# A change to a kernel

A Trainium2 kernel in Tile for eight cores. Each change is traced through the code before it is run; then its result is given, and at the end why.

## The inputs

From the reference program:

~~~python
kernel_name = 'mk_decoder_preln_d1_seqx_r4_6eade0'
~~~

The reference program's inputs, by name, type and shape, before any split over the cores:

~~~text
x: bfloat16 [8, 256, 256]
ctx_768: bfloat16 [8, 77, 192]
L0_attn_w_qkv: bfloat16 [768, 256]
L0_attn_w_proj: bfloat16 [256, 256]
L0_attn_b_proj: bfloat16 [256]
L0_attn_q_gamma: bfloat16 [16]
L0_attn_q_beta: bfloat16 [16]
L0_attn_k_gamma: bfloat16 [16]
L0_attn_k_beta: bfloat16 [16]
L0_xattn_Wq: bfloat16 [256, 256]
L0_xattn_bq: bfloat16 [256]
L0_xattn_Wk: bfloat16 [192, 256]
L0_xattn_bk: bfloat16 [256]
L0_xattn_Wv: bfloat16 [192, 256]
L0_xattn_bv: bfloat16 [256]
L0_xattn_W1: bfloat16 [256, 512]
L0_xattn_b1: bfloat16 [512]
L0_xattn_W2: bfloat16 [512, 256]
L0_xattn_b2: bfloat16 [256]
L0_ffn_wg: bfloat16 [8, 256]
L0_ffn_w1: bfloat16 [8, 512, 256]
L0_ffn_w3: bfloat16 [8, 512, 256]
L0_ffn_w2: bfloat16 [8, 256, 512]
~~~

## The kernel

This version passes the check below. Parts that the changes do not touch are left out, as marked.

~~~python
import numpy as np
import ml_dtypes
import concourse.bass as bass
from concourse import mybir
F32 = mybir.dt.float32
F16 = mybir.dt.float16
BF16 = mybir.dt.bfloat16
U16 = mybir.dt.uint16
U32 = mybir.dt.uint32
ACT = mybir.ActivationFunctionType
ALU = mybir.AluOpType
AX = mybir.AxisListType
RG = [list(range(8))]
def input_shard_spec():
    b3 = (("core_a", "core_b", "hbm"), None, None)
    return {
        "x": b3,
        "ctx_768": b3,
        "L0_ffn_w1": b3,
        "L0_ffn_w3": b3,
        "L0_ffn_w2": b3,
    }
def _consts():
    bf = ml_dtypes.bfloat16
    ident = np.eye(128, dtype=np.float32)
# ... lines 26 to 32 left out
    cosT = np.tile(np.cos(emb).T, (8, 1))
    sgn = np.where(np.arange(128) % 16 < 8, -1.0, 1.0)[:, None]
    sinT = np.tile(np.sin(emb).T, (8, 1)) * sgn
    def raw(a, dt):
        return np.ascontiguousarray(a.astype(dt)).view(np.uint16)
    c1 = np.concatenate([raw(ident, np.float16), raw(cmat, bf), raw(cmat @ swap, bf),
                         raw(ident, bf), raw(blk / 16.0, bf)], 1)
# ... lines 40 to 42 left out
    cf = np.concatenate([cf, np.tile(np.arange(8, dtype=np.float32), (128, 1))], 1)
    c2 = np.concatenate([raw(cf, np.float32), raw(cosT, np.float16), raw(sinT, np.float16)], 1)
    return c1, c2
def kernel(tc, ins, outs):
    nc = tc.nc
    V, S, P, G = nc.vector, nc.scalar, nc.tensor, nc.gpsimd
    out = outs[0]
    c1_np, c2_np = _consts()
    c1_d = nc.inline_tensor(c1_np, name="c1")
    c2_d = nc.inline_tensor(c2_np, name="c2")
    with tc.sbuf_pool(name="sb", bufs=1) as sb, \
            tc.sbuf_pool(name="wk", bufs=3) as wk, \
# ... lines 55 to 59 left out
        def T(shape, dt, name):
            return sb.tile(shape, dt, name=name)
        def W(shape, dt, name, bufs=None):
            return wk.tile(shape, dt, name=name, **({"bufs": bufs} if bufs else {}))
        def PA(dt=F32, n=512):
            return pa.tile([128, n], dt, name="pa_t")
        def PB(dt=F32, n=512, b=0):
            return (pb0, pb1, pb2)[b].tile([128, n], dt, name=f"pb{b}_t")
        x_sb = T([128, 2, 256], BF16, "x_sb")
        wqkv = T([128, 6, 256], BF16, "wqkv")
        c1 = T([128, 640], U16, "c1")
        c2 = T([128, 536], U16, "c2")
        vrow = T([14, 144], BF16, "vrow")
        w1n = T([128, 4, 256], BF16, "w1n")
# ... lines 74 to 78 left out
        wpj = T([128, 2, 256], BF16, "wpj")
        wqx = T([128, 2, 256], BF16, "wqx")
        wg_n = T([8, 256], BF16, "wg_n")
        W1 = T([128, 2, 512], BF16, "W1")
        W2 = T([128, 4, 256], BF16, "W2")
        bpj = T([128, 256], BF16, "bpj")
        b2b = T([128, 256], BF16, "b2b")
        wq_src = ins["L0_attn_w_qkv"][:, :].rearrange("(j p) c -> p j c", p=128)
        warm = T([128, 512], BF16, "warm")
        epsv = T([128, 3], F32, "epsv")
# ... lines 89 to 92 left out
        eps5, eps6, mhalf = epsv[:, 0:1], epsv[:, 1:2], epsv[:, 2:3]
        nc.sync.dma_start(out=x_sb[:], in_=ins["x"][0].rearrange("(t p) c -> p t c", p=128))
        S.dma_start(out=c1[:], in_=c1_d[:, :])
        nc.sync.dma_start(out=wqkv[:, 0:4, :], in_=wq_src[:, 0:4, :])
        for i, n in ((0, "q_gamma"), (2, "k_gamma"), (1, "q_beta"), (3, "k_beta")):
            src = ins["L0_attn_" + n][:]
            (nc.sync if i % 2 == 0 else G).dma_start(
                out=vrow[i:i + 1, :].rearrange("o (r d) -> o r d", r=9),
                in_=src.unsqueeze(0).unsqueeze(0).to_broadcast([1, 9, 16]))
        S.preload_act_table_set("natural_log_exp_and_others")
        nc.sync.dma_start(out=c2[:], in_=c2_d[:, :])
        nc.sync.dma_start(out=w1n[:], in_=ins["L0_ffn_w1"][0].rearrange("(t p) c -> p t c", p=128))
        nc.sync.dma_start(out=wqkv[:, 4:6, :], in_=wq_src[:, 4:6, :])
        nc.sync.dma_start(out=wpj[:], in_=ins["L0_attn_w_proj"][:].rearrange("(t p) c -> p t c", p=128))
        nc.sync.dma_start(out=w3n[:], in_=ins["L0_ffn_w3"][0].rearrange("(t p) c -> p t c", p=128))
        nc.sync.dma_start(out=ctx[:], in_=ins["ctx_768"][0])
        nc.sync.dma_start(out=wkx[:], in_=ins["L0_xattn_Wk"][:].rearrange("(t p) c -> p t c", p=96))
        nc.sync.dma_start(out=wvx[:], in_=ins["L0_xattn_Wv"][:].rearrange("(t p) c -> p t c", p=96))
        nc.sync.dma_start(out=vrow[4:6, 0:128], in_=ins["L0_xattn_bq"][:].rearrange("(j p) -> j p", p=128))
        nc.sync.dma_start(out=vrow[6:8, 0:128], in_=ins["L0_xattn_bk"][:].rearrange("(j p) -> j p", p=128))
        nc.sync.dma_start(out=vrow[8:10, 0:128], in_=ins["L0_xattn_bv"][:].rearrange("(j p) -> j p", p=128))
        nc.sync.dma_start(out=vrow[10:14, 0:128], in_=ins["L0_xattn_b1"][:].rearrange("(j p) -> j p", p=128))
        nc.sync.dma_start(out=w2n[:], in_=ins["L0_ffn_w2"][0].rearrange("(t p) c -> p t c", p=128))
        nc.sync.dma_start(out=bpj[:], in_=ins["L0_attn_b_proj"][:].unsqueeze(0).to_broadcast([128, 256]))
        nc.sync.dma_start(out=wqx[:], in_=ins["L0_xattn_Wq"][:].rearrange("(t p) c -> p t c", p=128))
        nc.sync.dma_start(out=W1[:], in_=ins["L0_xattn_W1"][:].rearrange("(t p) c -> p t c", p=128))
        nc.sync.dma_start(out=W2[:], in_=ins["L0_xattn_W2"][:].rearrange("(t p) c -> p t c", p=128))
        nc.sync.dma_start(out=b2b[:], in_=ins["L0_xattn_b2"][:].unsqueeze(0).to_broadcast([128, 256]))
        nc.sync.dma_start(out=wg_n[:], in_=ins["L0_ffn_wg"][:, :])
        pwarm = pf.tile([128, 512], F32, name="pwarm")
        def fill(k, n=256):
            for _ in range(k):
                P.matmul(pwarm[:, 0:n], lhsT=warm[:, 0:128], rhs=warm[:, 0:n], start=True, stop=True)
        fill(7, 512)
        idh = c1[:, 0:128].bitcast(F16)
        ccs = c1[:, 128:384].bitcast(BF16)
        idb = c1[:, 384:512].bitcast(BF16)
        bd = c1[:, 512:640].bitcast(BF16)
        cf = c2[:, 0:24].bitcast(F32)
        cosT = c2[:, 24:280].bitcast(F16)
        sinT = c2[:, 280:536].bitcast(F16)
        mE, mO = cf[:, 0:1], cf[:, 1:2]
        iota8 = cf[:, 4:12]
        vaug = T([128, 2, 16, 17], F16, "vaug")
        v2aug = T([77, 16, 17], F16, "v2aug")
        G.memset(vaug[:, :, :, 16:17], 1.0)
        G.memset(v2aug[:, :, 16:17], 1.0)
        D = {}
        nodes = {}
        LAG = 4.0
        NB = {"a": 4, 0: 1, 1: 1, 2: 1}
        def N(name, eng, dur, fn, deps=(), al=(), at=0.0, bias=0.0):
            assert name not in nodes, name
            nodes[name] = dict(eng=eng, dur=dur, fn=fn, deps=list(deps), al=list(al), at=at, bias=bias, n=len(nodes))
        xnT = T([128, 2, 256], F16, "xnT")
        mv1 = T([128, 2, 2], F32, "mv1")
# ... lines 149 to 152 left out
        for t in range(2):
            N(("st", t), "V", .335, lambda t=t: V.bn_stats(st1[:, t, :], x_sb[:, t, :]), at=11.02)
            N(("ag", t), "V", .075, lambda t=t: V.bn_aggr(mv1[:, t, :], st1[:, t, :]), [("st", t)])
            N(("ln1", t), "S", .188, lambda t=t: S.activation(lv1[:, t:t + 1], mv1[:, t, 1:2], ACT.Ln, bias=eps5),
              [("ag", t)])
            N(("ex1", t), "S", .1, lambda t=t: S.activation(rs1[:, t:t + 1], lv1[:, t:t + 1], ACT.Exp, scale=-0.5),
              [("ln1", t)])
            N(("xn1", t), "V", .256, lambda t=t: V.tensor_scalar(
                xn1[t][:], x_sb[:, t, :], mv1[:, t, 0:1], rs1[:, t:t + 1], ALU.subtract, ALU.mult), [("ex1", t)])
            def tr1(t=t):
                pt = D["xnp", t] = PB(F16, 256, t)
                for c in range(2):
                    P.transpose(pt[:, c * 128:(c + 1) * 128], xn1[t][:, c * 128:(c + 1) * 128], idh)
            N(("tr1", t), "P", .12, tr1, [("xn1", t)], al=[(t, [("xc", t)])], at=12.1)
            N(("xc", t), "V", .2, lambda t=t: V.tensor_copy(
                xnT[:, :, t * 128:(t + 1) * 128], D["xnp", t][:].rearrange("p (c t) -> p c t", c=2)), [("tr1", t)])
        wqkT = T([128, 2, 4, 256], F16, "wqkT")
        def wqk(jj, c):
            ps = D["wqk", jj, c] = PA()
            for n_, j in enumerate((jj, jj + 2)):
                P.matmul(ps[:, n_ * 256:(n_ + 1) * 256], lhsT=wqkv[:, j, c * 128:(c + 1) * 128], rhs=ccs,
                         start=True, stop=True)
        def wqk_ev(jj, c, eng):
            (S.copy if eng == "S" else V.tensor_copy)(
                wqkT[:, c, jj::2, :], D["wqk", jj, c][:].rearrange("p (n f) -> p n f", n=2))
        for jj in range(2):
            for c in range(2):
                N(("wqk", jj, c), "P", .23, lambda jj=jj, c=c: wqk(jj, c), at=12.48, al=[("a", [("wev", jj, c)])])
                N(("wev", jj, c), "S", .478, lambda jj=jj, c=c: wqk_ev(jj, c, "S"), [("wqk", jj, c)])
        vec = T([128, 18], F32, "vec")
# ... lines 183 to 185 left out
        def vecs():
            pvv = D["pvv"] = PB(BF16, 32, 2)
            P.transpose(pvv[:, 0:4], vrow[0:4, 0:128], idb[0:4, 0:4])
            P.transpose(pvv[:, 14:18], vrow[0:4, 8:136], idb[0:4, 0:4])
        def vecs_ev():
            V.tensor_copy(vec[:, 0:4], D["pvv"][:, 0:4])
            V.tensor_copy(vec[:, 14:18], D["pvv"][:, 14:18])
# ... lines 193 to 207 left out
        QEO = [T([128, 2, 2, 128], F16, f"qeo{j}") for j in range(2)]
        KT = [T([128, 512], F16, f"qr{j}") for j in range(2)]
        def qk_mm(j, n_):
            ps = PA()
            D["qk" if n_ == 0 else "qs", j] = ps
            for s_ in range(2):
                for c in range(2):
                    P.matmul(ps[:, s_ * 256:(s_ + 1) * 256],
                             lhsT=wqkT[:, c, s_ * 2 + j, n_ * 128:(n_ + 1) * 128], rhs=xnT[:, c, :],
                             start=(c == 0), stop=(c == 1))
        def q_sq(j):
            sq = D["sq", j] = W([128, 512], BF16, "sq")
            S.square(sq[:], D["qk", j][:])
        def q_var(j):
            var = D["var", j] = PB(b=j)
            P.matmul(var[:], lhsT=bd, rhs=D["sq", j][:], start=True, stop=True)
        def q_ln(j):
            lv = D["lv", j] = W([128, 512], F32, "lv")
            S.activation(lv[:], D["var", j][:], ACT.Ln, bias=eps6)
        def q_ex(j):
            rs = D["rs", j] = W([128, 512], F16, "rsq")
            S.activation(rs[:], D["lv", j][:], ACT.Exp, scale=-0.5)
        def q_b(j):
            qb = D["qb", j] = W([128, 512], F16, "qb")
            V.tensor_tensor(qb[:], D["qs", j][:], sg_[:].rearrange("p s q -> p (s q)"), ALU.mult)
        def q_a(j):
            qa = D["qa", j] = W([128, 512], F16, "qa")
            V.tensor_tensor(qa[:], D["qk", j][:], cg[:].rearrange("p s q -> p (s q)"), ALU.mult)
        def q_c(j):
            qc = D["qc", j] = W([128, 512], F16, "qc")
            V.tensor_tensor(qc[:], D["qa", j][:], D["qb", j][:], ALU.add)
        def q_d(j):
            qd = D["qd", j] = W([128, 512], F16, "qd")
            V.tensor_tensor(qd[:], D["qc", j][:], D["rs", j][:], ALU.mult)
        def q_r(j):
            V.tensor_tensor(KT[j][:], D["qd", j][:], bt[:].rearrange("p s q -> p (s q)"), ALU.add)
        def q_eo(j, eo):
            qrv = KT[j][:, 0:256].rearrange("p (t q) -> p t q", t=2)
            V.tensor_scalar(QEO[j][:, :, eo, :], qrv, (mE, mO)[eo], None, ALU.mult)
# ... lines 247 to 276 left out
        def own_ev(i, hf):
            o = hf * 512
            (S.copy if i == 0 else V.tensor_copy)(own[i][:, o:o + 512], D["own", i][:, o:o + 512])
        cc_box = []
        def bcast(i):
            if i == 0:
                cm = tc.collective(replica_groups=RG, shared_outs=[a[:] for a in allw], sems=3)
                cc_box.append(cm)
                cc_box.append(cm.__enter__())
            cc = cc_box[1]
            D["inc", i] = cc.remote_dma_broadcast_einops(allw[i][:], own[i][:], remote_sem=cc.sems[i],
                                                         repeat="R p f -> S p R f")
            if i == 2:
                for k in range(3):
                    cc.wait_inc(cc.sems[k], D["inc", k], acquire=[allw[k][:]])
                cc_box[0].__exit__(None, None, None)
# ... lines 293 to 302 left out
        def wv_T():
            pv = D["pv"] = PB(BF16, 512, 2)
            for c in range(2):
                for j in range(2):
                    P.transpose(pv[:, c * 256 + j * 128:c * 256 + (j + 1) * 128],
                                wqkv[:, 4 + j, c * 128:(c + 1) * 128], idb)
        def v_mm():
            pvt = D["v"] = PB(b=1)
            for t in range(2):
                for c in range(2):
                    P.matmul(pvt[:, t * 256:(t + 1) * 256], lhsT=xnT[:, c, t * 128:(t + 1) * 128], rhs=wvT[:, c, :],
                             start=(c == 0), stop=(c == 1))
# ... lines 315 to 320 left out
        PTs = [T([128, 2, 4, 2, 2, 128], BF16, f"PT{t}") for t in range(2)]
        def sscore(t, j, gp):
            scs = D["sc", t, j, gp] = [PA(), PA()]
            for kt in range(2):
                for gi in range(2):
                    g = gp * 2 + gi
                    P.matmul(scs[gi][:, kt * 256:(kt + 1) * 256],
                             lhsT=KT[j][32 * g:32 * g + 32, 256 + kt * 128:256 + (kt + 1) * 128],
                             rhs=QEO[j][32 * g:32 * g + 32, t, :, :], start=True, stop=True)
        def sexp(t, j, g):
            S.activation(PTs[t][:, j, g, :, :, :],
                         D["sc", t, j, g // 2][g % 2][:].rearrange("p (a b q) -> p a b q", a=2, b=2),
                         ACT.Exp, scale=0.25)
        SE, SC = [], []
# ... lines 335 to 346 left out
        yT = T([96, 2, 77], BF16, "yT")
        k2 = T([128, 2, 2, 77], F16, "k2")
        xb = T([128, 2, 256], F32, "xb")
        kb = T([128, 2, 2], F32, "kb")
        def vecs2():
            pvv2 = D["pvv2"] = PB(BF16, 32, 2)
            P.transpose(pvv2[:, 0:14], vrow[:, 0:128], idb[0:14, 0:14])
        def kb_prep():
            for eo, m in enumerate((mE, mO)):
                G.tensor_tensor(kb[:, :, eo], vec[:, 6:8], m.to_broadcast([128, 2]), ALU.mult)
        def wp_T():
            pw = D["wp"] = PB(BF16, 512, 1)
            for c in range(2):
                for j in range(2):
                    P.transpose(pw[:, c * 256 + j * 128:c * 256 + (j + 1) * 128],
                                wpj[:, j, c * 128:(c + 1) * 128], idb)
        def wg_T():
            pw = D["wg"] = PB(BF16, 512, 2)
            for c in range(2):
                P.transpose(pw[:, c * 8:c * 8 + 8], wg_n[:, c * 128:(c + 1) * 128], idb[0:8, 0:8])
        def y_T():
            pw = D["yp"] = PB(BF16, 512, 2)
            for c in range(2):
                P.transpose(pw[0:96, c * 80:c * 80 + 77], ctx[:, c * 96:(c + 1) * 96], idb[0:77, 0:77])
        def k2_mm():
            pk = D["pk"] = PB(b=2)
            for c in range(2):
                for t in range(2):
                    P.matmul(pk[:, c * 128:c * 128 + 77], lhsT=wkx[:, t, c * 128:(c + 1) * 128], rhs=yT[:, t, :],
                             start=(t == 0), stop=(t == 1))
        def k2_ev(eo):
            V.scalar_tensor_tensor(k2[:, :, eo, :], D["pk"][:, 0:256].rearrange("p (c f) -> p c f", c=2)[:, :, 0:77],
                                   (mE, mO)[eo], kb[:, :, eo].unsqueeze(2).to_broadcast([128, 2, 77]),
                                   ALU.mult, ALU.add)
        def v2_mm():
            pv2 = D["pv2"] = PB(b=2)
            for t in range(2):
                P.matmul(pv2[0:77, 0:256], lhsT=yT[:, t, :], rhs=wvx[:, t, :], start=(t == 0), stop=(t == 1))
        for t in range(2):
            N(("xb", t), "G", .623, lambda t=t: G.tensor_tensor(xb[:, t, :], x_sb[:, t, :], bpj[:], ALU.add), at=19.0)
        N("vec2", "P", .06, vecs2, at=17.6, al=[(2, ["vec2E"])])
        N("vec2E", "V", .075, lambda: V.tensor_copy(vec[:, 4:14], D["pvv2"][:, 4:14]), ["vec2"])
        N("kb", "G", .3, kb_prep, ["vec2E"])
        N("wpT", "P", .26, wp_T, ["vmm"], at=15.0, al=[(1, ["wpE"])])
        N("wpE", "V", .33, lambda: V.tensor_copy(wpT[:], D["wp"][:].rearrange("p (c f) -> p c f", c=2)), ["wpT"])
        N("wgT", "P", .06, wg_T, at=20.9, al=[(2, ["wgE"])])
        N("wgE", "V", .07, lambda: V.tensor_copy(wgT[:], D["wg"][:, 0:16].rearrange("p (c f) -> p c f", c=2)), ["wgT"])
        N("yT", "P", .12, y_T, at=16.0, al=[(2, ["yE"])])
        N("yE", "V", .145, lambda: V.tensor_copy(
            yT[:], D["yp"][0:96, 0:160].rearrange("p (c f) -> p c f", c=2)[:, :, 0:77]), ["yT"])
        N("k2", "P", .16, k2_mm, ["yE", "vec2E"], at=16.3, al=[(2, [("k2E", 0), ("k2E", 1)])])
        for eo in range(2):
            N(("k2E", eo), "V", .25, lambda eo=eo: k2_ev(eo), ["k2", "kb"])
        N("v2", "P", .26, v2_mm, ["yE"], at=16.6, al=[(2, ["v2E"])])
        N("v2E", "V", .331, lambda: V.tensor_copy(
            v2aug[:, :, 0:16], D["pv2"][0:77, 0:256].rearrange("p (h d) -> p h d", h=16)), ["v2"])
        def rstd(var, tag, act):
            rs = W([128, 1], F32, "rs_" + tag)
            if act:
                lv = W([128, 1], F32, "lv_" + tag)
                S.activation(lv[:], var, ACT.Ln, bias=eps5)
                S.activation(rs[:], lv[:], ACT.Exp, scale=-0.5)
            else:
                ve = W([128, 1], F32, "ve_" + tag)
                V.tensor_scalar(ve[:], var, 1e-5, None, ALU.add)
                G.tensor_tensor(rs[:], ve[:], mhalf, ALU.pow)
            return rs
        def chain(t, act2, act3):
            E = {}
            PT = PTs[t]
            P2 = T([77, 4, 2, 2, 128], BF16, f"P2_{t}")
            x1t = T([128, 256], F32, f"x1_{t}")
            x1bt = T([128, 256], F32, f"x1b_{t}")
            x2t = T([128, 256], F32, f"x2_{t}")
            xT2 = T([128, 2, 128], F16, f"xn2T{t}")
            q2t = T([128, 2, 128], F16, f"q2_{t}")
            x3t = T([128, 2, 128], F16, f"xn3T{t}")
            D["x2", t], D["x3", t] = x2t, x3t
            def av(g):
                if g == 0:
                    E["po"] = PB(b=t)
                po, j = E["po"], g // 4
                for h in range(2 * g, 2 * g + 2):
                    for kt in range(2):
                        P.matmul(po[:, h * 17:(h + 1) * 17], lhsT=PT[:, j, (h % 8) // 2, kt, h % 2, :],
                                 rhs=vaug[:, kt, h, :], start=(kt == 0), stop=(kt == 1))
            def recip(tag):
                pov = E["po"][:, 0:272].rearrange("p (h d) -> p h d", h=16)
                rec = E["rec"] = W([128, 16], F32, "rec" + tag)
                V.reciprocal(rec[:].unsqueeze(2), pov[:, :, 16:17])
            def norm(tag):
                pov = E["po"][:, 0:272].rearrange("p (h d) -> p h d", h=16)
                rec = E["rec"]
                on = W([128, 16, 16], F16, "on" + tag)
                V.tensor_tensor(on[:], pov[:, :, 0:16], rec[:].unsqueeze(2).to_broadcast([128, 16, 16]), ALU.mult)
                E["tr"] = on[:].rearrange("p h d -> p (h d)")
            def tr():
                pt = E["pt"] = PB(F16, 256, t)
                for c in range(2):
                    P.transpose(pt[:, c * 128:(c + 1) * 128], E["tr"][:, c * 128:(c + 1) * 128], idh)
            def cp(dst):
                V.tensor_copy(dst[:], E["pt"][:].rearrange("p (c t) -> p c t", c=2))
            def o_cp():
                E["oT"] = W([128, 2, 128], F16, "oTs")
                cp(E["oT"])
            def proj():
                pp = E["pp"] = PB(b=t)
                for c in range(2):
                    P.matmul(pp[:, 0:256], lhsT=E["oT"][:, c, :], rhs=wpT[:, c, :], start=(c == 0), stop=(c == 1))
            def stats(xt, tag):
                st = W([128, 6], F32, "st_" + tag)
                V.bn_stats(st[:], xt[:])
                mv = E["mv"] = W([128, 2], F32, "mv_" + tag)
                V.bn_aggr(mv[:], st[:])
            def x1():
                V.tensor_tensor(x1t[:], E["pp"][:, 0:256], xb[:, t, :], ALU.add)
            def r2():
                E["rs"] = rstd(E["mv"][:, 1:2], "l2", act2)
            def x1bias():
                G.tensor_tensor(x1bt[:], x1t[:], b2b[:], ALU.add)
            def xn(xt, tag):
                x = W([128, 256], F16, "xn" + tag)
                V.tensor_scalar(x[:], xt[:], E["mv"][:, 0:1], E["rs"][:], ALU.subtract, ALU.mult)
                E["tr"] = x[:]
            def q2():
                pq = E["pq"] = [PB(b=t), PA()]
                for c2 in range(2):
                    for c in range(2):
                        P.matmul(pq[c2][:, 0:128], lhsT=wqx[:, c, c2 * 128:(c2 + 1) * 128],
                                 rhs=xT2[:, c, :], start=(c == 0), stop=(c == 1))
            def q2ev0():
                V.tensor_scalar(q2t[:, 0, :], E["pq"][0][:, 0:128], vec[:, 4:5], None, ALU.add)
            def q2ev1():
                S.activation(q2t[:, 1, :], E["pq"][1][:, 0:128], ACT.Identity, bias=vec[:, 5:6])
            def xsc(gp):
                scs = E["xs", gp] = [PA(), PA()]
                for c in range(2):
                    for eo in range(2):
                        o = (c * 2 + eo) * 128
                        for gi in range(2):
                            g = gp * 2 + gi
                            P.matmul(scs[gi][0:77, o:o + 128], lhsT=k2[32 * g:32 * g + 32, c, eo, :],
                                     rhs=q2t[32 * g:32 * g + 32, c, :], start=True, stop=True)
            def xexp(g):
                S.activation(P2[:, g, :, :, :],
                             E["xs", g // 2][g % 2][0:77, :].rearrange("p (a b q) -> p a b q", a=2, b=2),
                             ACT.Exp, scale=0.25)
            def xav(g):
                if g == 0:
                    E["po"] = PB(b=t)
                for c in range(2):
                    for eo in range(2):
                        h = c * 8 + g * 2 + eo
                        P.matmul(E["po"][:, h * 17:(h + 1) * 17], lhsT=P2[:, g, c, eo, :],
                                 rhs=v2aug[:, h, :], start=True, stop=True)
            def o2ev():
                E["oT"] = W([128, 2, 128], F16, "oTx")
                for c in range(2):
                    V.tensor_scalar(E["oT"][:, c, :], E["pt"][:, c * 128:(c + 1) * 128], vec[:, 8 + c:9 + c], None, ALU.add)
            def ff1():
                ph = E["ph"] = [PB(b=t), PA()]
                for i in range(4):
                    for c in range(2):
                        P.matmul(ph[i % 2][:, (i // 2) * 128:(i // 2 + 1) * 128], lhsT=W1[:, c, i * 128:(i + 1) * 128],
                                 rhs=E["oT"][:, c, :], start=(c == 0), stop=(c == 1))
            E["hT"] = T([128, 4, 128], F16, f"hT{t}")
            def relu(i):
                hT = E["hT"]
                src = E["ph"][i % 2][:, (i // 2) * 128:(i // 2 + 1) * 128]
                if i % 2 == 0:
                    V.tensor_scalar(hT[:, i, :], src, vec[:, 10 + i:11 + i], 0.0, ALU.add, ALU.max)
                else:
                    S.activation(hT[:, i, :], src, ACT.Relu, bias=vec[:, 10 + i:11 + i])
            def ff2():
                py = E["py"] = PB(b=t)
                for i in range(4):
                    P.matmul(py[:, 0:256], lhsT=E["hT"][:, i, :], rhs=W2[:, i, :], start=(i == 0), stop=(i == 3))
            def x2():
                V.tensor_tensor(x2t[:], E["py"][:, 0:256], x1bt[:], ALU.add)
            def r3():
                E["rs"] = rstd(E["mv"][:, 1:2], "l3", act3)
            def noop():
                pass
            def rlog():
                pl = E["pl"] = PB(b=t)
                for c in range(2):
                    P.matmul(pl[:, 0:8], lhsT=x3t[:, c, :], rhs=wgT[:, c, :], start=(c == 0), stop=(c == 1))
            def route():
                lg = W([128, 8], F32, "lg")
                V.tensor_copy(lg[:], E["pl"][:, 0:8])
                m8 = W([128, 8], F32, "m8")
                V.max(m8[:], lg[:])
                ix = W([128, 8], U32, "ix")
                V.max_index(ix[:], m8[:], lg[:])
                ixf = E["ixf"] = W([128, 2], F32, "ixf")
                V.tensor_copy(ixf[:], ix[:, 0:2])
                dl = E["dl"] = W([128, 1], F32, "dl")
                V.tensor_tensor(dl[:], m8[:, 0:1], m8[:, 1:2], ALU.subtract)
            def tanh():
                th = E["th"] = W([128, 1], F32, "th")
                S.activation(th[:], E["dl"][:], ACT.Tanh, scale=0.5)
            def route2():
                w12 = W([128, 2], F32, "w12")
                th, ixf = E["th"], E["ixf"]
                V.tensor_scalar(w12[:, 0:1], th[:], 0.5, 0.5, ALU.mult, ALU.add)
                V.tensor_scalar(w12[:, 1:2], th[:], -0.5, 0.5, ALU.mult, ALU.add)
                e1 = W([128, 8], F32, "e1")
                e2 = W([128, 8], F32, "e2")
                V.tensor_scalar(e1[:], iota8, ixf[:, 0:1], w12[:, 0:1], ALU.is_equal, ALU.mult)
                V.tensor_scalar(e2[:], iota8, ixf[:, 1:2], w12[:, 1:2], ALU.is_equal, ALU.mult)
                we = D["we", t] = T([128, 8], F32, f"we{t}")
                V.tensor_tensor(we[:], e1[:], e2[:], ALU.add)
            c = lambda n: ("c", n, t)
            def K(n, eng, dur, fn, deps, al=(), **kw):
                N(c(n), eng, dur, fn, deps, al, **kw)
            for g in range(8):
                K(("av", g), "P", .105, lambda g=g: av(g),
                  [("se", t, g // 4, g % 4), ("vE", g // 4)] + ([c(("av", g - 1))] if g else [("vE", 1)]),
                  [(t, [c("rec"), c("norm")])] if g == 0 else [])
            K("rec", "V", .165, lambda: recip("s"), [c(("av", 7))])
            K("norm", "V", .335, lambda: norm("s"), [c("rec")])
            K("tr", "P", .13, tr, [c("norm")], [(t, [c("ocp")])])
            K("ocp", "V", .198, o_cp, [c("tr")])
            K("proj", "P", .26, proj, [c("ocp"), "wpE"], [(t, [c("x1")])])
            K("x1", "V", .335, x1, [c("proj"), ("xb", t)])
            K("st2", "V", .42, lambda: stats(x1t, "l2"), [c("x1")])
            K("x1b", "G", .62, x1bias, [c("x1")], at=20.6)
            K("r2", "S", .3, r2, [c("st2")])
            K("xn2", "V", .323, lambda: xn(x1t, "2"), [c("r2")])
            K("tr2", "P", .13, tr, [c("xn2")], [(t, [c("cp2")])])
            K("cp2", "V", .198, lambda: cp(xT2), [c("tr2")])
            K("q2", "P", .25, q2, [c("cp2"), "vec2E"], [(t, [c("q2v")]), ("a", [c("q2s")])], at=19.0)
            K("q2v", "V", .19, q2ev0, [c("q2")])
            K("q2s", "S", .251, q2ev1, [c("q2")])
            for gp in range(2):
                K(("xs", gp), "P", .32, lambda gp=gp: xsc(gp), [c("q2v"), c("q2s"), ("k2E", 0), ("k2E", 1)] + ([c(("xs", 0))] if gp else []),
                  [("a", [c(("xe", gp * 2 + gi))]) for gi in range(2)])
                for gi in range(2):
                    K(("xe", gp * 2 + gi), "S", .478, lambda g=gp * 2 + gi: xexp(g), [c(("xs", gp))] + ([c(("xe", gp * 2 + gi - 1))] if gp + gi else []))
            for g in range(4):
                K(("xav", g), "P", .105, lambda g=g: xav(g), [c(("xe", g)), "v2E"] + ([c(("xav", g - 1))] if g else []),
                  [(t, [c("recx"), c("normx")])] if g == 0 else [])
            K("recx", "V", .165, lambda: recip("x"), [c(("xav", 3))])
            K("normx", "V", .335, lambda: norm("x"), [c("recx")])
            K("trx", "P", .13, tr, [c("normx")], [(t, [c("o2")])])
            K("o2", "V", .39, o2ev, [c("trx")])
            K("ff1", "P", .53, ff1, [c("o2")], [(t, [c(("rl", 0)), c(("rl", 2))]), ("a", [c(("rl", 1)), c(("rl", 3))])])
            for i in range(4):
                K(("rl", i), "VS"[i % 2], .258, lambda i=i: relu(i), [c("ff1")])
            K("ff2", "P", .53, ff2, [c(("rl", i)) for i in range(4)], [(t, [c("x2")])], at=20.6)
            K("x2", "V", .335, x2, [c("ff2"), c("x1b")])
            K("st3", "V", .42, lambda: stats(x2t, "l3"), [c("x2")])
            K("r3", "S" if act3 else "G", .3 if act3 else .6, r3, [c("st3")])
            K("xn3", "V", .323, lambda: xn(x2t, "3"), [c("r3")])
            K("tr3", "P", .13, tr, [c("xn3")], [(t, [c("cp3")])])
            K("cp3", "V", .198, lambda: cp(x3t), [c("tr3")], bias=0 if t else LAG)
            K("rlog", "P", .04, rlog, [c("cp3"), "wgE"], [(t, [c("route")])])
            K("route", "V", .95, route, [c("rlog")])
            K("tanh", "S", .1, tanh, [c("route"), "tbl"])
            K("we", "V", .9, route2, [c("tanh")])
        N("tbl", "S", 1.283, lambda: S.preload_act_table_set("silu_and_others"), [("c", ("xe", 3), 1), ("c", "r3", 0)])
        chain(0, True, True)
        chain(1, True, False)
        w1v = allw[0][:].rearrange("p e (c i) -> p e c i", c=2)
        w3v = allw[1][:].rearrange("p e (c i) -> p e c i", c=2)
        w2v = allw[2][:].rearrange("p e (i h) -> p e i h", i=4)
        fin = T([128, 2, 8, 256], BF16, "fin")
        def m_h(t, e, q):
            wv_ = (w1v, w3v)[q // 2]
            if q % 2 == 0:
                D["hh", t, e, q // 2] = PA()
            ps = D["hh", t, e, q // 2]
            for i in (0, 1) if q % 2 == 0 else (2, 3):
                for c in range(2):
                    P.matmul(ps[:, i * 128:(i + 1) * 128], lhsT=wv_[:, e, c, i * 128:(i + 1) * 128],
                             rhs=D["x3", t][:, c, :], start=(c == 0), stop=(c == 1))
        def m_silu(t, e):
            sg = D["sg", t, e] = W([128, 512], BF16, "sg", 6)
            S.activation(sg[:], D["hh", t, e, 0][:], ACT.Silu)
        def m_gate(t, e):
            gg = D["gg", t, e] = W([128, 512], BF16, "gg", 6)
            V.tensor_tensor(gg[:], D["hh", t, e, 1][:], D["sg", t, e][:], ALU.mult)
        def m_y(t, e):
            py = D["my", t, e] = PB(b=0 if e % 2 == 0 else 2)
            gg = D["gg", t, e]
            for i in range(4):
                P.matmul(py[:, 0:256], lhsT=gg[:, i * 128:(i + 1) * 128], rhs=w2v[:, e, i, :],
                         start=(i == 0), stop=(i == 3))
        def m_acc(t, e):
            na = W([128, 256], F32, f"acc{t}") if e < 7 else T([128, 256], BF16, f"fo{t}")
            src = D["x2", t] if e == 0 else D["acc", t]
            V.scalar_tensor_tensor(na[:], D["my", t, e][:, 0:256], D["we", t][:, e:e + 1], src[:], ALU.mult, ALU.add)
            D["acc", t] = na
        def fin_bc(t):
            with tc.collective(replica_groups=RG, shared_outs=[fin[:, t]], sems=1) as cc:
                inc = cc.remote_dma_broadcast_einops(fin[:, t], D["acc", t][:], remote_sem=cc.sems[0],
                                                     repeat="R p f -> S p R f")
                cc.wait_inc(cc.sems[0], inc, acquire=[fin[:, t]])
            nc.sync.dma_start(out=out[:, t * 128:(t + 1) * 128, :].rearrange("b p c -> p b c"), in_=fin[:, t])
        for t in range(2):
            for e in range(8):
                m = lambda n, t=t, e=e: (n, t, e)
                n_ = t * 8 + e
                pe = [("h", (n_ - 1) // 8, (n_ - 1) % 8, 3)] if n_ else []
                pe += [("y", (n_ - 2) // 8, (n_ - 2) % 8)] if n_ > 1 else []
                late = -LAG if (t, e) == (0, 7) else 0
                for q in range(4):
                    N(("h", t, e, q), "P", .27, lambda t=t, e=e, q=q: m_h(t, e, q),
                      [("c", "cp3", t), ("arr", q // 2), ("c", ("xs", 1), 1)] + (pe if q == 0 else [("h", t, e, q - 1)]),
                      [("a", [m("silu" if q == 0 else "gate")])] if q % 2 == 0 else [], bias=late if q == 3 else 0)
                N(m("silu"), "S", .478, lambda t=t, e=e: m_silu(t, e), [("h", t, e, 1), "tbl"])
                N(m("gate"), "V", .602, lambda t=t, e=e: m_gate(t, e), [m("silu"), ("h", t, e, 3)])
                N(m("y"), "P", .54, lambda t=t, e=e: m_y(t, e), [m("gate"), ("arr", 2), ("c", "rlog", t)],
                  [(0 if e % 2 == 0 else 2, [m("acc")])], bias=-LAG if t == 0 and e > 5 else 0)
                N(m("acc"), "V", .396, lambda t=t, e=e: m_acc(t, e),
                  [m("y"), ("c", "we", t)] + ([m("acc", t, e - 1)] if e else []))
            N(("fin", t), "G", 3.0, lambda t=t: fin_bc(t), [("acc", t, 7)])
        names = list(nodes)
        succ = {n: [] for n in names}
        for n in names:
            for d in nodes[n]["deps"]:
                succ[d].append(n)
        prio = {}
        def rank(n):
            if n not in prio:
                prio[n] = nodes[n]["dur"] + .12 + max([rank(m_) for m_ in succ[n]], default=0.0) + nodes[n]["bias"]
            return prio[n]
        for n in names:
            rank(n)
        end_, start_, hist = {}, {}, {p: [] for p in NB}
        free = {}
        order = []
        def est(n):
            nd = nodes[n]
            t0 = nd["at"]
            for d in nd["deps"]:
                if d not in end_:
                    return None
                t0 = max(t0, end_[d] + ({"V": .13, "S": .02}.get(nd["eng"], .0) if nodes[d]["eng"] == nd["eng"] else .16))
            used = {}
            for p, _ in nd["al"]:
                k = len(hist[p]) + used.get(p, 0) - NB[p]
                used[p] = used.get(p, 0) + 1
                if k >= 0:
                    for u in hist[p][k]:
                        if u not in end_:
                            return None
                        t0 = max(t0, end_[u] + .1)
            return max(t0, free.get(nd["eng"], 0.0))
        left = list(names)
        while left:
            cand = [(est(n), n) for n in left]
            cand = [(t0, -prio[n], nodes[n]["n"], n) for t0, n in cand if t0 is not None]
            t0, _, _, n = min(cand)
            nd = nodes[n]
            if True:
                better = [c_ for c_ in cand if nodes[c_[3]]["eng"] == nd["eng"] and c_[0] < t0 + min(.25, max(nd["dur"] - .1, .01))]
                t0, _, _, n = min(better, key=lambda c_: (c_[1], c_[2]))
                nd = nodes[n]
            start_[n], end_[n] = t0, t0 + nd["dur"] * (1.9 if nd["eng"] == "P" and t0 < 13.6 else 1.0)
            free[nd["eng"]] = end_[n]
            for p, us in nd["al"]:
                hist[p].append(us)
            order.append(n)
            left.remove(n)
        order.sort(key=lambda n: start_[n])
        with tc.manual_schedule():
            TICK, FULL = 3.413, 10.23
            CO = {"av": 68, "xav": 68, "xs": 256, "sc": 256, "wqk": 512, "tr1": 256, "tr": 256, "tr2": 256, "trx": 256,
                  "tr3": 256, "qk": 1024, "qs": 1024, "var": 512, "ownT": 1024, "wvT": 512, "wpT": 512, "vmm": 1024,
                  "v2": 512, "k2": 308, "proj": 512, "q2": 512, "ff1": 1024, "ff2": 1024, "h": 512, "y": 1024, "yT": 150}
            def cols(n):
                kind = n if isinstance(n, str) else n[0] if n[0] != "c" else n[1] if isinstance(n[1], str) else n[1][0]
                return CO.get(kind, 20)
            pe = [n for n in order if nodes[n]["eng"] == "P"]
            real, room, fills = {}, {}, {}
            prev = 12.6
            for n in pe:
                k = int((start_[n] - FULL) // TICK)
                real[k] = real.get(k, 0) + cols(n)
                gap = start_[n] - prev
                if gap > .18 and prev > 12.6:
                    room.setdefault(int((prev - FULL) // TICK), []).append([int((gap - .07) / .11), n])
                prev = max(end_[n], 12.6)
            for k, gaps in room.items():
                need = -(-((3700 if k < 4 else 4700) - real.get(k, 0)) // 256)
                total = sum(g_ for g_, _ in gaps)
                for g_, n in sorted(gaps, key=lambda z: z[0]):
                    if need <= 0:
                        break
                    fills[n] = min(g_, -(-need * g_ // total))
                    need, total = need - fills[n], total - g_
            for n in order:
                nd = nodes[n]
                if n in fills:
                    k = fills[n]
                    fill(k)
                if nd["fn"]:
                    nd["fn"]()
        D["order"] = [(n, start_[n], end_[n]) for n in order]
~~~

## The check

Each version is built for the chip and then run in the instruction-level simulator with its race detector on. The run must end, and the outputs must be finite and agree with the reference within bounds. A version can fail by a data race, a semaphore race, a deadlock, NaN or inf, wrong values, a read of memory that it has not written, or a refusal by the build. The simulator fills memory that was never written with NaN and refuses most reads of bytes that still belong to an earlier tile. Tile gives a tile its slot at its first write; tiles of one tag take their slots in the order in which the code first writes them, while other ready work may be reordered; a deadlock over slots is found when the kernel is built.

## Change 1, to the kernel above

~~~diff
--- before.py
+++ after.py
@@ -7,6 +7,7 @@
 BF16 = mybir.dt.bfloat16
 U16 = mybir.dt.uint16
 U32 = mybir.dt.uint32
+I32 = mybir.dt.int32
 ACT = mybir.ActivationFunctionType
 ALU = mybir.AluOpType
 AX = mybir.AxisListType
@@ -119,6 +120,8 @@
         nc.sync.dma_start(out=W2[:], in_=ins["L0_xattn_W2"][:].rearrange("(t p) c -> p t c", p=128))
         nc.sync.dma_start(out=b2b[:], in_=ins["L0_xattn_b2"][:].unsqueeze(0).to_broadcast([128, 256]))
         nc.sync.dma_start(out=wg_n[:], in_=ins["L0_ffn_wg"][:, :])
+        bqr = T([1, 2, 128], BF16, "bqr")
+        nc.sync.dma_start(out=bqr[:], in_=ins["L0_xattn_bq"][:].rearrange("(o j p) -> o j p", o=1, j=2))
         pwarm = pf.tile([128, 512], F32, name="pwarm")
         def fill(k, n=256):
             for _ in range(k):
@@ -400,6 +403,119 @@
         N("v2", "P", .26, v2_mm, ["yE"], at=16.6, al=[(2, ["v2E"])])
         N("v2E", "V", .331, lambda: V.tensor_copy(
             v2aug[:, :, 0:16], D["pv2"][0:77, 0:256].rearrange("p (h d) -> p h d", h=16)), ["v2"])
+        SELF_MAX, CROSS_MAX = 75.0, 75.0
+        sqg = [T([128, 512], BF16, f"sqg{j}") for j in range(2)]
+        head_cols = bd[:, ::16]
+        flg = T([1, 2], I32, "flg")
+        gmx = T([128, 2], BF16, "gmx")
+        gms = T([128, 2, 128], BF16, "gms")
+        gtm = T([128, 2, 2, 77], BF16, "gtm")
+        gxm = T([77, 1], BF16, "gxm")
+        bqs = T([1, 2, 128], BF16, "bqs")
+        def g_norm():
+            ps = D["gn"] = PB(b=2)
+            for j in range(2):
+                for ch in range(4):
+                    o = (ch // 2) * 32 + (ch % 2) * 16 + j * 8
+                    P.matmul(ps[:, o:o + 8], lhsT=sqg[j][:, ch * 128:(ch + 1) * 128], rhs=head_cols,
+                             start=True, stop=True)
+        def g_row():
+            ps = D["gr"] = PB(BF16, 512, 2)
+            for i in range(2):
+                P.transpose(ps[0:1, i * 128:(i + 1) * 128], gmx[:, i:i + 1], idb)
+        def g_flag():
+            m2 = W([1, 2], F32, "gm2")
+            V.tensor_reduce(m2[:], D["gr"][0:1, 0:256].rearrange("p (a b) -> p a b", a=2), AX.X, ALU.max)
+            pr = W([1, 1], F32, "gpr")
+            V.tensor_tensor(pr[:], m2[:, 0:1], m2[:, 1:2], ALU.mult)
+            V.tensor_scalar(flg[:, 0:1], pr[:], 0.98 * (SELF_MAX * 4 / 16) ** 2, None, ALU.is_le)
+        for j in range(2):
+            N(("sqg", j), "G", 1.24, lambda j=j: G.tensor_tensor(sqg[j][:], KT[j][:], KT[j][:], ALU.mult), [("qr", j)])
+        N("gnorm", "P", .2, g_norm, [("sqg", 0), ("sqg", 1)], al=[(2, ["gmax"])])
+        N("gmax", "V", .15, lambda: V.tensor_reduce(
+            gmx[:], D["gn"][:, 0:64].rearrange("p (a b) -> p a b", a=2), AX.X, ALU.max), ["gnorm"])
+        N("grow", "P", .06, g_row, ["gmax"], al=[(2, ["gflag"])])
+        N("gflag", "V", .6, g_flag, ["grow"])
+        def g_gram():
+            ps = D["gg"] = PB(b=2)
+            for c2 in range(2):
+                for c in range(2):
+                    w = wqx[:, c, c2 * 128:(c2 + 1) * 128]
+                    P.matmul(ps[:, c2 * 128:(c2 + 1) * 128], lhsT=w, rhs=w, start=(c == 0), stop=False)
+                P.matmul(ps[:, c2 * 128:(c2 + 1) * 128], lhsT=bqr[:, c2, :], rhs=bqs[:, c2, :], start=False, stop=True)
+        def g_u():
+            ps = D["gu"] = PB(b=2)
+            for c2 in range(2):
+                P.matmul(ps[:, c2 * 154:(c2 + 1) * 154], lhsT=gms[:, c2, :], rhs=k2[:, c2, :, :], start=True, stop=True)
+        def g_val():
+            ps = D["gv"] = PB(b=2)
+            for c2 in range(2):
+                for eo in range(2):
+                    P.matmul(ps[0:77, c2 * 8:(c2 + 1) * 8], lhsT=gtm[:, c2, eo, :], rhs=head_cols,
+                             start=(eo == 0), stop=(eo == 1))
+        def g_xrow():
+            ps = D["gxr"] = PB(BF16, 512, 2)
+            P.transpose(ps[0:1, 0:77], gxm[:], idb[0:77, 0:77])
+        def g_xflag():
+            m1 = W([1, 1], F32, "gm1")
+            V.tensor_reduce(m1[:], D["gxr"][0:1, 0:77], AX.X, ALU.max)
+            V.tensor_scalar(flg[:, 1:2], m1[:], 0.96 * (CROSS_MAX / (4 * 2 ** .5 * 16)) ** 2, None, ALU.is_le)
+        N("bqs", "G", .15, lambda: G.tensor_scalar(bqs[:], bqr[:], 1.0 / 256.0, None, ALU.mult), at=21.3)
+        N("ggram", "P", .42, g_gram, ["bqs"], at=20.0, al=[(2, ["gms"])])
+        N("gms", "V", .33, lambda: V.tensor_tensor(
+            gms[:], D["gg"][:, 0:256].rearrange("p (c f) -> p c f", c=2),
+            bd.unsqueeze(1).to_broadcast([128, 2, 128]), ALU.mult), ["ggram"])
+        N("gu", "P", .2, g_u, ["gms", ("k2E", 0), ("k2E", 1)], al=[(2, ["gtm"])])
+        N("gtm", "V", .38, lambda: V.tensor_tensor(
+            gtm[:], D["gu"][:, 0:308].rearrange("p (c e k) -> p c e k", c=2, e=2), k2[:], ALU.mult), ["gu"])
+        N("gval", "P", .1, g_val, ["gtm"], al=[(2, ["gxm"])])
+        N("gxm", "V", .1, lambda: V.tensor_reduce(gxm[:], D["gv"][0:77, 0:16], AX.X, ALU.max), ["gval"])
+        N("gxrow", "P", .06, g_xrow, ["gxm"], al=[(2, ["gxflag"])])
+        N("gxflag", "V", .3, g_xflag, ["gxrow"])
+        ENG3 = [mybir.EngineType.PE, mybir.EngineType.DVE, mybir.EngineType.Activation]
+        def guarded(k, body):
+            fv = nc.values_load(flg[0:1, k:k + 1], engines=ENG3, min_val=0, max_val=1,
+                                skip_runtime_bounds_check_because="the flag is the result of a comparison, 0 or 1")
+            with tc.If(fv == 0):
+                body()
+        def self_fix(t, po):
+            PT = PTs[t]
+            for j in range(2):
+                for g in range(4):
+                    r = slice(32 * g, 32 * g + 32)
+                    ps = PB(b=2)
+                    for eo in range(2):
+                        P.matmul(ps[:, eo * 256:(eo + 1) * 256], lhsT=QEO[j][r, t, eo, :], rhs=KT[j][r, 256:512],
+                                 start=True, stop=True)
+                    soft = soft_rows(ps[:].rearrange("p (e k) -> p e k", e=2), 256)
+                    pt = PB(BF16, 512, 2)
+                    for kt in range(2):
+                        for eo in range(2):
+                            o = (kt * 2 + eo) * 128
+                            P.transpose(pt[:, o:o + 128], soft[:, eo, kt * 128:(kt + 1) * 128], idb)
+                    V.tensor_copy(PT[:, j, g, :, :, :], pt[:].rearrange("p (a b q) -> p a b q", a=2, b=2))
+        def cross_fix(P2, q2t):
+            for c in range(2):
+                for g in range(4):
+                    r = slice(32 * g, 32 * g + 32)
+                    ps = PB(b=2)
+                    for eo in range(2):
+                        P.matmul(ps[:, eo * 77:(eo + 1) * 77], lhsT=q2t[r, c, :], rhs=k2[r, c, eo, :],
+                                 start=True, stop=True)
+                    soft = soft_rows(ps[:, 0:154].rearrange("p (e k) -> p e k", e=2), 77)
+                    pt = PB(BF16, 512, 2)
+                    for eo in range(2):
+                        P.transpose(pt[0:77, eo * 128:(eo + 1) * 128], soft[:, eo, 0:77], idb)
+                    V.tensor_copy(P2[:, g, c, :, :], pt[0:77, 0:256].rearrange("p (b q) -> p b q", b=2))
+        def soft_rows(sc, n):
+            mx = W([128, 2], F32, "fmx")
+            V.tensor_reduce(mx[:], sc, AX.X, ALU.max)
+            nm = W([128, 2], F32, "fnm")
+            V.tensor_scalar(nm[:], mx[:], -0.25, None, ALU.mult)
+            soft = W([128, 2, 256], BF16, "fsoft")
+            for eo in range(2):
+                S.activation(soft[:, eo, 0:n], sc[:, eo, :], ACT.Exp, bias=nm[:, eo:eo + 1], scale=0.25)
+            return soft
         def rstd(var, tag, act):
             rs = W([128, 1], F32, "rs_" + tag)
             if act:
@@ -422,8 +538,8 @@
             q2t = T([128, 2, 128], F16, f"q2_{t}")
             x3t = T([128, 2, 128], F16, f"xn3T{t}")
             D["x2", t], D["x3", t] = x2t, x3t
-            def av(g):
-                if g == 0:
+            def av(g, redo=False):
+                if g == 0 and not redo:
                     E["po"] = PB(b=t)
                 po, j = E["po"], g // 4
                 for h in range(2 * g, 2 * g + 2):
@@ -491,8 +607,8 @@
                 S.activation(P2[:, g, :, :, :],
                              E["xs", g // 2][g % 2][0:77, :].rearrange("p (a b q) -> p a b q", a=2, b=2),
                              ACT.Exp, scale=0.25)
-            def xav(g):
-                if g == 0:
+            def xav(g, redo=False):
+                if g == 0 and not redo:
                     E["po"] = PB(b=t)
                 for c in range(2):
                     for eo in range(2):
@@ -563,7 +679,16 @@
                 K(("av", g), "P", .105, lambda g=g: av(g),
                   [("se", t, g // 4, g % 4), ("vE", g // 4)] + ([c(("av", g - 1))] if g else [("vE", 1)]),
                   [(t, [c("rec"), c("norm")])] if g == 0 else [])
-            K("rec", "V", .165, lambda: recip("s"), [c(("av", 7))])
+            def fix_self():
+                self_fix(t, E["po"])
+                for g in range(8):
+                    av(g, True)
+            def fix_cross():
+                cross_fix(P2, q2t)
+                for g in range(4):
+                    xav(g, True)
+            K("ifs", "PSV", .4, lambda: guarded(0, fix_self), [c(("av", 7)), "gflag"])
+            K("rec", "V", .165, lambda: recip("s"), [c("ifs")])
             K("norm", "V", .335, lambda: norm("s"), [c("rec")])
             K("tr", "P", .13, tr, [c("norm")], [(t, [c("ocp")])])
             K("ocp", "V", .198, o_cp, [c("tr")])
@@ -586,7 +711,8 @@
             for g in range(4):
                 K(("xav", g), "P", .105, lambda g=g: xav(g), [c(("xe", g)), "v2E"] + ([c(("xav", g - 1))] if g else []),
                   [(t, [c("recx"), c("normx")])] if g == 0 else [])
-            K("recx", "V", .165, lambda: recip("x"), [c(("xav", 3))])
+            K("ifx", "PSV", .4, lambda: guarded(1, fix_cross), [c(("xav", 3)), "gxflag"])
+            K("recx", "V", .165, lambda: recip("x"), [c("ifx")])
             K("normx", "V", .335, lambda: norm("x"), [c("recx")])
             K("trx", "P", .13, tr, [c("normx")], [(t, [c("o2")])])
             K("o2", "V", .39, o2ev, [c("trx")])
@@ -676,6 +802,8 @@
         end_, start_, hist = {}, {}, {p: [] for p in NB}
         free = {}
         order = []
+        def engs(nd):
+            return nd["eng"] if nd["eng"] == "PSV" else [nd["eng"]]
         def est(n):
             nd = nodes[n]
             t0 = nd["at"]
@@ -692,7 +820,7 @@
                         if u not in end_:
                             return None
                         t0 = max(t0, end_[u] + .1)
-            return max(t0, free.get(nd["eng"], 0.0))
+            return max([t0] + [free.get(e_, 0.0) for e_ in engs(nd)])
         left = list(names)
         while left:
             cand = [(est(n), n) for n in left]
@@ -700,11 +828,12 @@
             t0, _, _, n = min(cand)
             nd = nodes[n]
             if True:
-                better = [c_ for c_ in cand if nodes[c_[3]]["eng"] == nd["eng"] and c_[0] < t0 + min(.25, max(nd["dur"] - .1, .01))]
+                better = [c_ for c_ in cand if set(engs(nodes[c_[3]])) & set(engs(nd)) and c_[0] < t0 + min(.25, max(nd["dur"] - .1, .01))]
                 t0, _, _, n = min(better, key=lambda c_: (c_[1], c_[2]))
                 nd = nodes[n]
             start_[n], end_[n] = t0, t0 + nd["dur"] * (1.9 if nd["eng"] == "P" and t0 < 13.6 else 1.0)
-            free[nd["eng"]] = end_[n]
+            for e_ in engs(nd):
+                free[e_] = end_[n]
             for p, us in nd["al"]:
                 hist[p].append(us)
             order.append(n)
@@ -718,7 +847,7 @@
             def cols(n):
                 kind = n if isinstance(n, str) else n[0] if n[0] != "c" else n[1] if isinstance(n[1], str) else n[1][0]
                 return CO.get(kind, 20)
-            pe = [n for n in order if nodes[n]["eng"] == "P"]
+            pe = [n for n in order if nodes[n]["eng"] in ("P", "PSV")]
             real, room, fills = {}, {}, {}
             prev = 12.6
             for n in pe:
~~~

### Trace

1. The diff, hunk by hunk.
 - `I32` is added.
 - `bqr` [1,2,128] BF16 is loaded as the last input DMA on sync.
 - New tiles: `sqg`, `flg`, `gmx`, `gms`, `gtm`, `gxm`, `bqs`, and `head_cols`, a strided view of `bd`.
 - New nodes: `sqg`, `gnorm`, `gmax`, `grow`, `gflag`, `bqs`, `ggram`, `gms`, `gu`, `gtm`, `gval`, `gxm`, `gxrow`, `gxflag`. Their PSUM is pool 2.
 - `guarded`, `self_fix`, `cross_fix` and `soft_rows` are added, with tags `fmx`, `fnm`, `fsoft` and more pool 2 tiles.
 - `av` and `xav` take `redo`.
 - Nodes `ifs` and `ifx` have engine "PSV" and sit ahead of `rec` and `recx`.
 - The list scheduler learns of nodes that hold three engines.

2. Are the norms indexed right? `o = (ch // 2) * 32 + (ch % 2) * 16 + j * 8`: j=0, ch=0 gives 0; j=1, ch=1 gives 24; j=0, ch=2 gives 32; j=1, ch=3 gives 56. Columns 0..63 are all written, and `gmax` reads 0:64 as 2 by 32. `KT` columns 0:256 are q and 256:512 are k, so the two halves are q and k. Each matmul is a complete group with start and stop, so clearing the bank's bits does no harm.

3. Does `g_gram` accumulate correctly? For c2=0: start at c=0, add c=1, add the one-partition product `bqr` by `bqs`, stop. Only then does c2=1 start in other columns of the bank. The Trainium skill's PSUM page says `first_mm` clears bits, not data, so the finished group survives. `bqs` is `bqr`/256, written by GpSimd SBUF to SBUF. It is written before `ggram`, which names it as a dependency.

4. `g_u` writes 2 x 154 = 308 columns, and `gtm` reads 0:308. `g_val` writes 16 columns on 77 partitions, and `gxm` reads exactly these. `g_row` writes row 0, columns 0:256, which `g_flag` reads. `g_xrow` writes 77 columns of row 0, which `g_xflag` reads. Transpose outputs are BF16 like their inputs. No unwritten byte is read. `bd` and part of the constants come from `_consts`, partly left out.

5. Do the fixes redo the right thing? `self_fix` swaps lhsT and rhs of `sscore`, subtracts a row maximum, and transposes back into `PT[:, j, g]` as [kt, eo, q], matching `av`. `cross_fix` writes `P2[:, g, c]` for 77 rows, as `xav` reads it. `redo=True` keeps `E["po"]`. With ordinary normalised q and k the product lies far under 0.98 x 18.75², so the body is likely skipped. Values look sound either way.

6. Who frees pool 2 for the conditional bodies? `NB` gives pool 2 one buffer, as the author's scheduler counts it. Every ordinary user declares it, for instance `al=[(2, ["gms"])]`, and `est` refuses an allocation until the former tile's readers have ended. The new node is `K("ifs", "PSV", .4, lambda: guarded(0, fix_self), [c(("av", 7)), "gflag"])`: no `al`. `ifx` is the same. Yet the bodies call `ps = PB(b=2)` and `pt = PB(BF16, 512, 2)`, eight times each.

7. Is that harmless inside the body? First trip: `ps` is read by the `fmx` reduction and the two Exp activations, all traced before `pt` is first written. `pt` is read by the V copy before the next `ps`. So one slot suffices inside. The `fmx`, `fnm` and `fsoft` tags have three slots each and their readers come at once.

8. Is it harmless at the body's entry? Suppose the order puts a pool 2 writer, then `ifs` or `ifx`, then that writer's V reader. The body's first matmul needs the slot. The slot is released only after the reader, and the reader stands behind the conditional on V's stream. V's part of the body waits for P's. That is a cycle, whether or not the branch is taken, because slots are assigned at build time. The question is whether the order can come out so.

9. First place, `ifs` of t=0. `gflag` has ended, so `gr` is free. The next pool 2 user may start at `gflag`+.10, while `ifs` may start at `gflag`+.16, since "V" is not equal to "PSV". For `wgT`, duration .06, the look-ahead is `max(nd["dur"] - .1, .01)` = .01, so `ifs` is not in `better`, and `wgT` would be taken first. It ends at +.16. `wgE` may start at +.32. `ifs` at +.16 is then minimal and has the longer tail, so it would precede `wgE`. This needs `gflag` to end at about 20.8 or later, because `wgT` has `at=20.9`. Possible, not established.

10. Second place, `ifs` of t=1. The chain `ggram` → `gms` → `gu` → `gtm` → `gval` → `gxm` → `gxrow` → `gxflag` starts after `bqs` at 21.3 and alternates P and V. In it pool 2 is occupied in most of the interval from about 21.6 for some three microseconds. After `ggram` P is free at once, while `gms` must wait .16. By start time alone a ready `ifs` could come before `gms` there. The second half's eight exponentials of .478 follow the first half's eight, so `av` 7 of t=1 likely comes after the end of this interval.

11. Third place, `ifx` of t=1. `tbl` depends on `xe` 3 of t=1, so it can take S for 1.283 before `xav` 3 is even scheduled. Afterwards `silu` (0,0) competes. Its rank runs through all later experts: about 11 to `h` (1,0), against about 6.4 from `ifx` through `cp3` of t=1. So the expert work of t=0 can outrank `ifx`, which needs P, S and V together. `y` of odd experts takes pool 2, `b=0 if e % 2 == 0 else 2`, and its `acc` on V comes .16 later at the earliest. `ifx` can land between them. The arrival times of `arr` are left out.

12. Remaining places. `order.sort` by start keeps each engine's order, and `engs` updates all three `free` entries. The flag is written by V and loaded by `values_load` on the three engines; Tile orders this read after the write. Exp in `ifx` of t=1 after `tbl` concerns table loads: the ScalarE page says a compiler pass puts a load before an activation that needs one. SBUF growth is a few KiB. No race is evident, as Tile places the semaphores.

13. Weighing. The arithmetic, operands and indices close. What stays open is pool 2: four conditionals use its one slot without being entered in `hist`, and by start time each could come between a P writer and its V reader. Three places may offer that gap, and none is excluded by a printed dependency. It cannot be fixed to one schedule without the left-out nodes, so a pass remains possible if all four miss the gaps. The forecast is a slot deadlock, found at the build.

Verdict before the run: it deadlocks (chance of passing: 39 in 100).

### Result

The version deadlocked.

~~~text
concourse.bass_interp.DeadlockException: Deadlock detected!
Tile pb2_t_1048 (needed by I-1047, BassTileConditionalBlock from kernel.py::479) is waiting for a slot of tag 'pb2_t' (without tag= or offset=, a tile's tag is its name) of pool 'pb2' (bufs=1); all of that tag's slots are held by pb2_t_1035.
If the tiles on a line above must be live at the same time, raise bufs= for their tag or give some of them another tag.
Core 0, ins I-1177, InstReciprocal from kernel.py::552 deadlocked waiting for instruction I-1174, InstMatmult from kernel.py::616 to complete in instruction I-1177
Core 0, ins I-1177, InstReciprocal from kernel.py::552 deadlocked waiting for instruction I-1171, InstMatmult from kernel.py::616 to complete in instruction I-1177
Core 0, ins I-1177, InstReciprocal from kernel.py::552 deadlocked waiting 
~~~

## Trying a fix

Steps 6 and 8 found it. Line 479 is `with tc.If`, so block I-1047 wants pb2_t_1048 while pb2_t_1035 holds bufs=1. Lines 616, `xav`, and 552, `recip`, show `ifx`; its t is unsettled, the message cut. `hist` must count both conditionals; `ifs` has the same slip.

~~~diff
--- before.py
+++ after.py
@@ -688,5 +688,5 @@
                 for g in range(4):
                     xav(g, True)
-            K("ifs", "PSV", .4, lambda: guarded(0, fix_self), [c(("av", 7)), "gflag"])
+            K("ifs", "PSV", .4, lambda: guarded(0, fix_self), [c(("av", 7)), "gflag"], [(2, [c("ifs")])])
             K("rec", "V", .165, lambda: recip("s"), [c("ifs")])
             K("norm", "V", .335, lambda: norm("s"), [c("rec")])
@@ -712,5 +712,5 @@
                 K(("xav", g), "P", .105, lambda g=g: xav(g), [c(("xe", g)), "v2E"] + ([c(("xav", g - 1))] if g else []),
                   [(t, [c("recx"), c("normx")])] if g == 0 else [])
-            K("ifx", "PSV", .4, lambda: guarded(1, fix_cross), [c(("xav", 3)), "gxflag"])
+            K("ifx", "PSV", .4, lambda: guarded(1, fix_cross), [c(("xav", 3)), "gxflag"], [(2, [c("ifx")])])
             K("recx", "V", .165, lambda: recip("x"), [c("ifx")])
             K("normx", "V", .335, lambda: norm("x"), [c("recx")])
~~~

Each conditional now starts after the last pool 2 reader has ended, and the next pool 2 writer starts after the conditional. Inside, one slot suffices. No printed reader of a pool 2 tile depends on a conditional that could wait for it, so the list scheduler should not run dry. The Exp of `ifx` behind `tbl`, and values that the deadlock hid, are the remaining risks; a pass is the likelier outcome. Chance of passing: 77 in 100.

The patched version passed the check.

The pass confirms the forecast: the deadlock is gone and no second fault shows; it was not run on a chip. Nothing printed shows that the check takes either branch, so the bodies, with the Exp behind `tbl`, may not have run. The patch cures the fault and keeps the change. It gives up overlap: pool 2 users now wait for each conditional, in the schedule, even when its branch is not taken. The entry for `ifs` mends the same slip, but no run tested it alone. No further printed place needs it.

## Why change 1 failed

The deciding rule comes from `est` and `hist`: an allocation made inside a node from a pool that `NB` counts must be declared in `al`, since, where no dependency does so, only that entry makes the order place it after the earlier tile's readers and before the next user. Before the change the printed nodes that allocate from pool 2 carried such entries, so no P writer was parted from its V reader by a node that needed the same slot.

On a chip. The build stops while the instructions are being ordered, so no program exists and nothing reaches a chip.

The trace in hindsight. Steps 6 and 8 decided it. Step 11 has a false number: "about 11 to `h` (1,0)". The chain gives silu, gate and y 1.98, plus six experts at 1.56, so 11.34, but every route passes `h` (0,7,3) or a late `y` of t=0, each with bias -4.0; the best is about 7.3. It still exceeds the recounted 6.42, so `silu` (0,0) does outrank `ifx`. That does not extend to all expert work of t=0: by the same count `y` (0,1), the first odd one, has about 4.5 and can precede `ifx` only by an earlier start. Nor does the route run "through all later experts": `y` (0,0) leads to `h` (0,2), past expert 1.

Step 10's exponentials "of .478" for the self scores rest on left-out lines; that duration is printed for other nodes. The failing run settles that one `ifx` fell into a gap. It leaves open which `t`, and whether the other half's `ifs` would have. The patched version declares all four conditionals, so its pass does not tell them apart.

To carry over. When a node added to this hand-made schedule allocates from a pool that `NB` counts, inside a conditional or not, check that its allocation is declared to the scheduler, so that it cannot take its place between the writer and the reader of a tile whose slot it needs.
